# A change to a kernel

A Trainium2 kernel in raw Bass. Each change is traced through the code before it is run; then its result is given, and at the end why.

## The inputs

From the reference program:

~~~python
kernel_name = 'mk_seq_preln_d2_jaxref_r8_0fda52'
~~~

The reference program's inputs, by name, type and shape:

~~~text
L0_attn_x: float32 [2, 1024, 128]
L0_attn_norm_attn_w: float32 [128]
L0_attn_Wq: float32 [128, 128]
L0_attn_Wk: float32 [128, 32]
L0_attn_Wv: float32 [128, 32]
L0_attn_Wo: float32 [128, 128]
L0_attn_qn_w: float32 [8]
L0_attn_kn_w: float32 [8]
L0_attn_ssm_norm_w: float32 [128]
L0_attn_Wx: float32 [128, 320]
L0_attn_Wdt: float32 [64, 128]
L0_attn_bdt: float32 [128]
L0_attn_A_log: float32 [128, 128]
L0_attn_Dp: float32 [128]
L0_attn_Wsel: float32 [128, 128]
L0_attn_bsel: float32 [128]
L0_attn_sel_gate: float32 [128]
L0_attn_Wimp: float32 [128, 128]
L0_attn_bimp: float32 [128]
L0_attn_Wg: float32 [128, 128]
L0_attn_bg: float32 [128]
L0_attn_Wout: float32 [128, 128]
L0_attn_norm_ffn_w: float32 [128]
L0_attn_W1: float32 [128, 1024]
L0_attn_W2: float32 [512, 128]
L0_ffn_scores: float32 [512, 8]
L0_ffn_expert_weights: float32 [512, 2]
L0_ffn_expert_indices: int32 [512, 2]
L0_ffn_w1: float32 [8, 128, 512]
L0_ffn_w2: float32 [8, 512, 128]
L0_ffn_bias: float32 [128]
L1_attn_W_dq: float32 [32, 128]
L1_attn_W_uq: float32 [128, 32]
L1_attn_W_dkv: float32 [32, 128]
L1_attn_W_uk: float32 [128, 32]
L1_attn_W_uv: float32 [128, 32]
L1_attn_W_o: float32 [128, 128]
L1_ffn_w_r1: float32 [128, 32]
L1_ffn_b_r1: float32 [32]
L1_ffn_w_r2: float32 [32, 8]
L1_ffn_b_r2: float32 [8]
L1_ffn_w_h1: float32 [128, 32]
L1_ffn_b_h1: float32 [32]
L1_ffn_w_h2: float32 [32, 1]
L1_ffn_b_h2: float32 [1]
L1_ffn_expert_w1: float32 [8, 256, 64]
L1_ffn_expert_b1: float32 [8, 64]
L1_ffn_expert_w2: float32 [8, 64, 384]
L1_ffn_expert_b2: float32 [8, 384]
L1_ffn_w_s1: float32 [256, 64]
L1_ffn_b_s1: float32 [64]
L1_ffn_w_s2: float32 [64, 384]
L1_ffn_b_s2: float32 [384]
L1_ffn_shared_weight: float32 []
L1_ffn_w_f1: float32 [128, 256]
L1_ffn_b_f1: float32 [256]
L1_ffn_w_f2: float32 [256, 128]
L1_ffn_b_f2: float32 [128]
L1_ffn_integration_weight: float32 [128]
L1_ffn_mu: float32 [128]
~~~

## The kernel

This version passes the check below. Parts that the changes do not touch are left out, as marked.

~~~python
import numpy as np
import concourse.bass as bass
from concourse import mybir
from contextlib import ExitStack, contextmanager
F32 = mybir.dt.float32
BF16 = mybir.dt.bfloat16
I32 = mybir.dt.int32
ALU = mybir.AluOpType
ACT = mybir.ActivationFunctionType
AX = mybir.AxisListType
D = 128
BATCH, SEQ = 2, 1024
T = BATCH * SEQ
BLK = 512
# ... lines 15 to 44 left out
        self.nc, self.ctx = nc, ctx
# ... lines 46 to 54 left out
    def sb(self, name, shape, dt=F32, ctx=None):
        return (ctx or self.ctx).enter_context(self.nc.sbuf_tensor(name, shape, dt))
    def sem(self, name):
        s = self.sem_ctx.enter_context(self.nc.semaphore(name))
        self.sems.append(s)
        return s
# ... lines 61 to 63 left out
        ctx = ExitStack()
# ... lines 65 to 73 left out
        for ctx, _ in self.stale:
# ... lines 75 to 80 left out
    def m(self, name, rows=128, lo=0, n=None):
        o = MOFF[name] + lo
        return self.mats[0:rows, o:o + (MATS[name] - lo if n is None else n)]
    def m_at(self, name, rows, cols=None):
# ... lines 85 to 87 left out
    def c(self, name, rows=128):
# ... lines 89 to 103 left out
def normalise(k, tag, src, ncols, outs, groups=1, eps=1e-5, centre=None):
# ... lines 105 to 107 left out
    with ExitStack() as ctx:
# ... lines 109 to 127 left out
        with nc.Block() as block:
            @block.tensor
            def _(pe):
# ... lines 131 to 141 left out
                for b in range(nb):
# ... lines 143 to 146 left out
                    for j in range(per):
                        jt = b * per + j
                        if groups == 1:
                            lhs = r[:, jt:jt + 1].to_broadcast([128, 128])
                        else:
                            lhs = rx[:, jt * groups:(jt + 1) * groups, :].rearrange("p g d -> p (g d)")
                        last = nc.tensor.matmul(k.bank[4 + b % 2][:, sl(j, TILE)], lhs, k.m("ident"),
                                                start=True, stop=True)
                    last.then_inc(spread, 1)
            @block.scalar
            def _(act):
                for b in range(nb):
                    if centre is not None:
                        act.wait_ge(src_ready, b + 1)
                    nc.scalar.activation(sq[:, sl(b)], src[:, sl(b)], ACT.Square).then_inc(squared, 1)
                act.wait_ge(var_ready, 1)
                nc.scalar.activation(sd[:, :], ve[:, :], ACT.Sqrt).then_inc(sd_ready, 1)
            @block.vector
            def _(dve):
                link = linker(dve, own)
                if centre is not None:
                    for b in range(nb):
                        dve.wait_ge(centred, b + 1)
                        nc.vector.tensor_copy(src[:, sl(b)], k.bank[b][:, :]).then_inc(src_ready, 1)
                dve.wait_ge(stat_done, 1)
                nc.vector.tensor_scalar_add(ve[:, :], stat, eps).then_inc(var_ready, 1)
                dve.wait_ge(sd_ready, 1)
                link(nc.vector.reciprocal(r[:, :], sd[:, :]))
                link(nc.vector.tensor_tensor(t[:, :], r[:, :], r[:, :], ALU.mult))
                link(nc.vector.tensor_tensor(t[:, :], t[:, :], ve[:, :], ALU.mult))
                link(nc.vector.tensor_scalar(t[:, :], t[:, :], -0.5, 1.5, ALU.mult, ALU.add))
                if groups == 1:
                    nc.vector.tensor_tensor(r[:, :], r[:, :], t[:, :], ALU.mult).then_inc(r_ready, 1)
                else:
                    wide = [128, width, HD]
                    nc.vector.tensor_tensor(rx[:, :, :], r[:, :].unsqueeze(2).to_broadcast(wide),
                                            t[:, :].unsqueeze(2).to_broadcast(wide), ALU.mult).then_inc(r_ready, 1)
                if centre is not None:
                    dve.wait_ge(src_ready, nb)
                for b in range(nb):
                    dve.wait_ge(spread, b + 1)
                    for out, w in outs:
                        nc.vector.scalar_tensor_tensor(out[:, sl(b)], src[:, sl(b)], 1.0 if w is None else w,
                                                       k.bank[4 + b % 2][:, :], ALU.mult, ALU.mult)\
                            .then_inc(scaled, 1)
Q_ORDER = [0, 0, 0, 1, 1, 1, 2, 2, 2]
K_ORDER = [0, 1, 2] * 3
def attention(k, tag, q_lin, k_lin, k_heads, v, causal, attn_t, front, units, tok=None, residual=False):
    nc = k.nc
    scale = float(HD) ** -0.5
# ... lines 197 to 203 stand in the diff
    CONSTS = 3 if causal else 1
    RING = 3
    with ExitStack() as ctx:
        qa = [k.sb(f"{tag}_qa{i}", [128, 4, SEQ], BF16, ctx) for i in range(RING)]
        ka = [k.sb(f"{tag}_ka{i}", [128, nk, SEQ], BF16, ctx) for i in range(RING)]
        qu = [k.sb(f"{tag}_qu{i}", [128, 4, SEQ], BF16, ctx) for i in range(2)]
        ku = [k.sb(f"{tag}_ku{i}", [128, nk, BLK], BF16, ctx) for i in range(2)]
        probs = [k.sb(f"{tag}_probs{i}", [128, 2, BLK], F32, ctx) for i in range(4)]
        mx = k.sb(f"{tag}_mx", [128, QT, 4], F32, ctx)
        mneg = k.sb(f"{tag}_mneg", [128, QT, 4], F32, ctx)
        mres = k.sb(f"{tag}_mres", [128, QT, 4], F32, ctx)
        mparts = k.sb(f"{tag}_mparts", [128, QT, 3, 4], BF16, ctx)
        mrow = k.sb(f"{tag}_mrow", [12, 2, BLK], BF16, ctx)
        osb = k.sb(f"{tag}_osb", [128, BLK], F32, ctx)
        rden = k.sb(f"{tag}_rden", [128, 4, 4], F32, ctx)
        if tok is None:
# ... lines 220 to 225 stand in the diff
        scores_exp = [k.bank[4], k.bank[5]]
        out_acc = k.bank[6]
        turned = k.bank[7]
        max_units = []
        for qt in range(QT):
            for j in range(4):
                max_units.append((qt, j, SEQ if not causal else (qt + 1) * TILE))
        exp_units = []
        for qb in range(2):
            for kt in range(QT if not causal else 4 * (qb + 1)):
                c0 = max(0, kt * TILE - qb * BLK) if causal else 0
                for hp in range(2):
                    exp_units.append((qb, kt, hp, c0))
        NM, NE = len(max_units), len(exp_units)
        half_end = [max(s for s, u in enumerate(exp_units) if u[0] == qb) for qb in range(2)]
        MID = half_end[0] + 1
        DUE = MID - 6 if not causal else MID - 5
        cost = [n + 70 for _, _, n in max_units]
        own_from = min(n for n in range(NM + 1) if sum(cost[n:]) * NE <= sum(cost) * (DUE + 1))
        stream = [(0, n) for n in range(own_from, NM)] + [(1, n) for n in range(own_from)]
        places, done, spent = [], 0, 0
        for place in range(2 * NE):
            upto = done
            while upto < NM and spent + cost[stream[upto][1]] / 2 <= sum(cost) * (place + 1) / (2 * NE):
                spent += cost[stream[upto][1]]
                upto += 1
            places.append(stream[done:upto])
            done = upto
        assert done == NM
        first_half = sum(1 for u in max_units if u[0] < QT // 2)
        assert own_from >= first_half
        def slot_of(unit):
# ... lines 258 to 267 stand in the diff
        mturned = [k.sem(f"{tag}_mturned{h}") for h in range(2)]
        mrow_ready = [k.sem(f"{tag}_mrow_ready{h}") for h in range(2)]
        mrow_sent = [k.sem(f"{tag}_mrow_sent{h}") for h in range(2)]
        exp_scored = k.sem(f"{tag}_exp_scored")
        probs_ready = k.sem(f"{tag}_probs_ready")
        pv_done = k.sem(f"{tag}_pv_done")
        osb_ready = k.sem(f"{tag}_osb_ready")
        oturned = k.sem(f"{tag}_oturned")
        normed = k.sem(f"{tag}_normed")
        own_dve = k.sem(f"{tag}_own_dve")
        own_norm = k.sem(f"{tag}_own_norm")
        final_turned = k.sem(f"{tag}_final_turned")
        final_copied = k.sem(f"{tag}_final_copied")
        vst = [k.sb(f"{tag}_vst{i}", [128, QT, nk, 32], F32, ctx) for i in range(2)]
        vst_cleared = k.sem(f"{tag}_vst_cleared")
        vstaged = k.sem(f"{tag}_vstaged")
        first_of = [min(i for i, u in enumerate(units) if u[1] == b) for b in range(2)]
        front.borrow(probs, qa, ka, ident_b, const_ready)
        def load_k(eng, i, j):
            g, b = units[i]
            heads = slice(g, g + 1) if shared else slice(4 * g, 4 * g + 4)
            eng.dma_start(ka[i % RING][HD * j:HD * j + HD, :, :], k_lin[K_ORDER[j], :, heads, sl(b, SEQ)])\
                .then_inc(loaded[i % 2], 16)
        with nc.Block() as block:
            @block.sync
            def _(sp):
                def load_part(i, p):
                    g, b = units[i]
# ... lines 296 to 303 stand in the diff
                        if K_ORDER[j] == p:
                            load_k(sp, i, j)
                        if Q_ORDER[j] == p:
                            sp.dma_start(qa[i % RING][HD * j:HD * j + HD, :, :],
                                         q_lin[Q_ORDER[j], :, 4 * g:4 * g + 4, sl(b, SEQ)]).then_inc(loaded[i % 2], 16)
                def load(i):
                    for p in range(3):
                        load_part(i, p)
                def rows(i, half):
                    sp.wait_ge(mrow_ready[half], i + 1)
                    for p in range(3):
                        sp.dma_start(qa[i % RING][MROW + p:MROW + p + 1, :, sl(half)],
                                     mrow[4 * p:4 * p + 4, half, :]).then_inc(mrow_sent[half], 16)
                def mirror(i):
# ... lines 318 to 352 stand in the diff
                    nc.gpsimd.tensor_copy(mask_kq[:, :], k.m("mask_kq")).then_inc(const_ready, 1)
                    nc.gpsimd.tensor_copy(mask_qk[:, :], k.m("mask_qk")).then_inc(const_ready, 1)
                pool.wait_ge(const_ready, CONSTS)
                for i in range(2):
                    nc.gpsimd.memset(vst[i][:, :, :, :], 0.0).then_inc(vst_cleared, 1)
# ... lines 358 to 368 stand in the diff
                    return 0 if shared else j
# ... lines 370 to 376 stand in the diff
                        hi = min(lo + BLK, w)
                        diag = causal and hi == w
                        if lo == 0:
                            lhs, rhs = qa[i % RING][0:64, j, sl(qt, TILE)], ka[i % RING][0:64, kj(j), 0:hi]
                        else:
                            lhs, rhs = qu[i % 2][64:128, j, sl(qt, TILE)], ku[i % 2][64:128, kj(j), 0:hi - BLK]
                        ins = nc.tensor.matmul(out[:, lo:hi], lhs, rhs, start=True, stop=not diag)
                        if diag:
                            ins = nc.tensor.matmul(out[:, w - TILE:w], ident_b[:, :], mask_qk[:, :], start=False,
                                                   stop=True)
                    ins.then_inc(max_scored, 1)
                def turn_max(i, half):
                    pe.wait_ge(mparts_ready[half], i + 1)
                    if i > 0:
                        pe.wait_ge(normed, 2 * i - 1 + half)
                    for t in range(4):
                        last = nc.tensor.matmul(turned[0:12, sl(t, TILE)],
                                                mparts[:, 4 * half + t, :, :].rearrange("p a j -> p (a j)"),
                                                ident_b[:, :], start=True, stop=True)
                    last.then_inc(mturned[half], 1)
                def exp_unit(i, s):
# ... lines 398 to 403 stand in the diff
                        if i > 0 or s > 0:
                            pe.wait_ge(probs_ready, 2 * (NE * i + s) + jj - 1)
                        j = 2 * hp + jj
                        out = scores_exp[jj]
                        diag = causal and kt // 4 == qb
                        ins = nc.tensor.matmul(out[:, c0:BLK], ka[i % RING][0:KROWS, kj(j), sl(kt, TILE)],
                                               qa[i % RING][0:KROWS, j, qb * BLK + c0:(qb + 1) * BLK], start=True,
                                               stop=not diag)
                        if diag:
                            ins = nc.tensor.matmul(out[:, c0:c0 + TILE], ident_b[:, :], mask_kq[:, :],
                                                   start=False, stop=True)
                        ins.then_inc(exp_scored, 1)
                def pv_quad(i, kt_slot, vstage, part):
                    qb, kt, _, c0 = exp_units[kt_slot]
                    if part == 0:
                        pe.wait_ge(probs_ready, 2 * (NE * i + kt_slot + 2))
                        if kt_slot == 0:
                            pe.wait_ge(vstaged, i + 1)
                        if kt_slot == 0 or kt_slot == MID:
                            pe.wait_ge(osb_ready, 2 * i + qb)
                    mid = (c0 + BLK) // 2
                    cols = slice(c0, mid) if part == 0 else slice(mid, BLK)
                    for j in range(4):
                        last = nc.tensor.matmul(out_acc[32 * j:32 * j + 32, cols], vstage[:, kt, kj(j), :],
                                                probs[(kt_slot + j // 2) % 4][:, j % 2, cols],
                                                start=kt == 0 and part == 0,
                                                stop=kt_slot + 1 == half_end[qb], skip_group_check=True)
                    if part == 1:
                        last.then_inc(pv_done, 2)
                def turn_out(i, qb):
                    pe.wait_ge(osb_ready, 2 * i + qb + 1)
                    pe.wait_ge(normed, 2 * i + qb)
                    if qb == 0:
                        pe.wait_ge(mrow_ready[1], i + 1)
                    elif i + 1 < UNITS:
                        pe.wait_ge(mrow_ready[0], i + 2)
                    for t in range(4):
                        last = nc.tensor.matmul(turned[:, sl(t, TILE)], osb[:, sl(t, TILE)], k.m("ident"),
                                                start=True, stop=True)
                    last.then_inc(oturned, 1)
                def first_pass(i, place):
                    for ahead, n in places[place]:
                        if i + ahead < UNITS:
                            max_unit(i + ahead, n)
                def body(i):
                    for s in range(NE):
                        odd = s % 2 == 1
                        if odd and s > 1:
                            products_with_v = (i, s - 3, vst[i % 2])
# ... lines 453 to 462 left out
                        if s == done_half[0] + 2 and i + 1 < UNITS:
# ... lines 464 to 471 left out
                front.tensor_first(pe)
                pe.wait_ge(const_ready, CONSTS)
                for n in range(own_from):
                    max_unit(0, n)
                    front.tensor_second(pe, n)
                    if n == first_half + 1:
                        turn_max(0, 0)
                for i in range(UNITS):
                    body(i)
                for part in range(2):
                    pv_quad(UNITS - 1, NE - 2, vst[1], part)
                turn_out(UNITS - 1, 1)
# ... lines 484 to 492 left out
            def _(act):
                def rows(i, half):
                    act.wait_ge(mturned[half], i + 1)
                    if i > 0:
                        act.wait_ge(mrow_sent[half], 48 * i)
                    nc.scalar.copy(mrow[:, half, :], turned[0:12, :]).then_inc(mrow_ready[half], 1)
# ... lines 499 to 502 left out
                def body(i):
                    for s in range(NE):
# ... lines 505 to 515 left out
                        if s == 3 and i + 1 < UNITS:
# ... lines 517 to 519 left out
                        if s == done_half[0] + 2 and i + 1 < UNITS:
                            rows(i + 1, 0)
                def stage(i):
# ... lines 523 to 527 left out
                    if i == first_of[b]:
                        front.v_wait(act, b)
                    heads = slice(g, g + 1) if shared else slice(4 * g, 4 * g + 4)
                    nc.scalar.copy(vst[i % 2][:, :, :, 0:HD], v[:, b * QT:(b + 1) * QT, heads, :]).then_inc(vstaged, 1)
                front.scalar_first(act)
                front.scalar_second(act)
                stage(0)
                rows(0, 0)
                front.scalar_third(act)
                for i in range(UNITS):
                    body(i)
                out_copy(UNITS - 1, 1)
# ... lines 540 to 543 left out
            def _(dve):
# ... lines 545 to 566 left out
                def out_norm(i, qb):
# ... lines 568 to 574 left out
                    nc.vector.tensor_tensor(dst, tv[:, :, :, 0:8],
                                            rden[:, :, :].unsqueeze(3).to_broadcast([128, 4, 4, 8]), ALU.mult)\
                        .then_inc(normed, 1)
                def body(i):
                    for s in range(NE):
                        for ahead, n in places[2 * s] + places[2 * s + 1]:
                            if i + ahead < UNITS:
# ... lines 582 to 584 left out
                            if (ahead, n) == (1, first_half - 1) and i + 1 < UNITS:
# ... lines 586 to 590 left out
                front.vector_first(dve)
                for n in range(own_from):
                    take_max(0, n)
                    front.vector_second(dve, n)
                    if n == first_half - 1:
                        combine(0, 0)
                for i in range(UNITS):
                    body(i)
                out_norm(UNITS - 1, 1)
# ... lines 600 to 630 left out
def one(lhs, rhs, rows=slice(0, 128), cols=slice(0, BLK)):
    return [(rows, cols, lhs, rhs, True, True)]
class HybridFront:
    Q_BANK = [0, 2, 1, 3]
    ROT_BANK = [1, 3, 6, 0]
    def __init__(self, k, d, ctx, x_in, consts_in, rest_in, hc, rall, v, work):
# ... lines 637 to 645 left out
        self.tq = k.sb("rope_q", [128, 2, SEQ], ctx=ctx)
# ... lines 647 to 665 left out
        self.hc_dve = k.sem("front_hc_dve")
        self.hc_act = k.sem("front_hc_act")
        self.sqc_ready = k.sem("front_sqc_ready")
        self.stat_c_done = k.sem("front_stat_c_done")
        self.q_made = k.sem("front_q_made")
        self.sqq_ready = k.sem("front_sqq_ready")
        self.k_made = k.sem("front_k_made")
        self.sqk_ready = k.sem("front_sqk_ready")
        self.rot_made = k.sem("front_rot_made")
        self.kr_made = k.sem("front_kr_made")
        self.s_made = k.sem("front_s_made")
        self.y0_ready = k.sem("front_y0_ready")
        self.rall_ready = k.sem("front_rall_ready")
        self.cos_done = k.sem("front_cos_done")
        self.sin_done = k.sem("front_sin_done")
        self.roped = k.sem("front_roped")
        self.spread_made = k.sem("front_spread_made")
        self.unit_ready = k.sem("front_unit_ready")
        self.rest_first = k.sem("front_rest_first")
        self.rest_second = k.sem("front_rest_second")
        self.own_act = k.sem("front_own_act")
        self.own_dve = k.sem("front_own_dve")
        self.v_made = k.sem("front_v_made")
        self.rs_made = k.sem("front_rs_made")
        self.rs_copied = k.sem("front_rs_copied")
        self.v_taken = k.sem("front_v_taken")
        self.part_ready = [[k.sem(f"front_part_ready{h}{p}") for p in range(3)] for h in range(2)]
        self.sent = [[k.sem(f"front_sent{h}{p}") for p in range(3)] for h in range(2)]
    def send(self, sp, h, p):
        sp.wait_ge(self.part_ready[h][p], 2)
        sp.dma_start(self.d["q_lin"][p][:, sl(h, SEQ)], self.qparts[p][:, sl(h, SEQ)]).then_inc(self.sent[h][p], 16)
        sp.wait_ge(self.part_ready[h][p], 3)
        lin = self.d["k_lin"][p, 0:32, sl(h, SEQ)].rearrange("c (n t) -> n c t", n=2)
        sp.dma_start(lin, self.kparts[p][sl(h, 64), :]).then_inc(self.sent[h][p], 16)
    def sync_first(self, sp, load_part):
        k, first = self.k, MOFF["eye96"]
        sp.dma_start(self.tq[:, :, :], self.d["rope_q"]).then_inc(self.tables_in, 16)
        sp.dma_start(self.tk[:, :, :], self.d["rope_k"]).then_inc(self.tables_in, 16)
        sp.dma_start(k.mats[:, first:], self.d["mats"][:, first:]).then_inc(self.rest_in, 16)
        self.send(sp, 0, 0)
        self.send(sp, 0, 1)
        load_part(0, 0)
        self.send(sp, 0, 2)
        load_part(0, 1)
        load_part(0, 2)
    def sync_second(self, sp):
        for p in range(3):
            self.send(sp, 1, p)
# ... lines 714 to 720 stand in the diff
    def v_wait(self, act, b):
        act.wait_ge(self.v_taken, 4)
    def scalar_third(self, act):
        pass
    def gpsimd_second(self, pool):
        nc = self.k.nc
        kr = slice(64, 128)
        for b in (2, 3):
            pool.wait_ge(self.unit_ready, b + 2)
            pool.wait_ge(self.part_ready[1][0], b - 1)
            nc.gpsimd.tensor_tensor(self.q_rest[b], self.q_main[b], self.qparts[0][:, sl(b)], ALU.subtract)\
                .then_inc(self.rest_second, 1)
        pool.wait_ge(self.unit_ready, 6)
        pool.wait_ge(self.part_ready[1][0], 3)
        pool.wait_ge(self.rest_second, 2)
        nc.gpsimd.tensor_tensor(self.k_rest[kr, :], self.k_main[kr, :], self.kparts[0][kr, :], ALU.subtract)\
            .then_inc(self.rest_second, 1)
        for b in (2, 3):
            pool.wait_ge(self.rest_second, 3)
            pool.wait_ge(self.part_ready[1][1], b - 1)
            nc.gpsimd.tensor_tensor(self.qparts[2][:, sl(b)], self.q_rest[b], self.qparts[1][:, sl(b)], ALU.subtract)\
                .then_inc(self.part_ready[1][2], 1)
        pool.wait_ge(self.part_ready[1][2], 2)
        pool.wait_ge(self.part_ready[1][1], 3)
        nc.gpsimd.tensor_tensor(self.kparts[2][kr, :], self.k_rest[kr, :], self.kparts[1][kr, :], ALU.subtract)\
            .then_inc(self.part_ready[1][2], 1)
    def tensor_first(self, pe):
        k, nc = self.k, self.k.nc
        bank, wc = k.bank, self.wc
        def c(b, n):
            pe.wait_ge(self.x_in[b // 2], 16)
            nc.tensor.matmul(bank[n][:, :], k.m("center"), k.x[:, sl(b)], start=True, stop=True)\
                .then_inc(self.c_made, 1)
        def q(b):
            pe.wait_ge(self.x_in[b // 2], 16)
            nc.tensor.matmul(bank[self.Q_BANK[b]][:, :], wc[:, 0:128], k.x[:, sl(b)], start=True, stop=True)\
                .then_inc(self.q_made, 1)
        def rot(b):
            nc.tensor.matmul(bank[self.ROT_BANK[b]][:, :], self.wr[:, 0:128], k.x[:, sl(b)], start=True, stop=True)\
                .then_inc(self.rot_made, 1)
        def narrow(n, h, weights, sem):
            for b in (2 * h, 2 * h + 1):
                last = nc.tensor.matmul(bank[n][sl(b, 32), :], weights, k.x[:, sl(b)], start=True, stop=True)
            last.then_inc(sem, 1)
        def stat_c(n, h):
            pe.wait_ge(self.sqc_ready, 2 * h + 2)
            for b in (2 * h, 2 * h + 1):
                last = nc.tensor.matmul(bank[n][sl(b, 32), :], k.m("stat_c"), self.sqc[b % 2][:, :], start=True,
# ... lines 769 to 958 left out
        rows = slice(0, 64)
# ... lines 960 to 1003 left out
    def vector_second(self, dve, n):
        k, nc = self.k, self.k.nc
        if n == 10:
            dve.wait_ge(self.v_made, 1)
            dve.wait_ge(self.rs_copied, 1)
            for j in range(4):
                nc.vector.tensor_tensor(self.v[:, :, :, :].rearrange("p (b j) g d -> p j b g d", j=4)[:, j],
                                        k.bank[6].rearrange("p (b j g d) -> p j b g d", b=NBLK, j=4, g=KV)[:, j],
                                        self.rs_tok[:, sl(j, 4)].unsqueeze(2).unsqueeze(3)
                                        .to_broadcast([128, NBLK, KV, HD]), ALU.mult)\
# ... lines 1014 to 1016 left out
def hybrid_attention(k, d, x_in, consts_in, rest_in, hc, rall, attn_t):
    with ExitStack() as ctx:
# ... lines 1019 to 1021 left out
        front = HybridFront(k, d, ctx, x_in, consts_in, rest_in, hc, rall, v, work)
        attention(k, "attn0", by_head(d["q_lin"]), by_head(d["k_lin"][:, 0:32]), KV, v, False, attn_t, front,
# ... lines 1024 to 1037 left out
def prepare_scan(k, d, ctx, hc, rall, bt, ct, b_turned, x_turned, xparts, sel, onehot, a_neg):
# ... lines 1039 to 1051 left out
    ones_set = k.sem("prep_ones")
# ... lines 1053 to 1073 left out
    sent = k.sem("prep_sent")
# ... lines 1075 to 1088 left out
    with nc.Block() as block:
        @block.tensor
        def _(pe):
            def product(what, b):
# ... lines 1093 to 1100 left out
                elif what == "z":
                    pe.wait_ge(dr_ready, b + 1)
                    pe.wait_ge(ones_set, 1)
# ... lines 1104 to 1115 left out
                elif what == "r1":
                    rows = sl(b, 32)
                    ins = nc.tensor.matmul(out[:, :], k.m_at("spread_1", rows).to_broadcast([32, 128]), rall[rows, :],
# ... lines 1119 to 1128 left out
            for b in range(NB):
                rows = sl(b, 32)
                nc.tensor.matmul(k.bank[4 + b][:, :], k.m_at("spread_s", rows).to_broadcast([32, 128]), rall[rows, :],
# ... lines 1132 to 1230 left out
        def _(pool):
            nc.gpsimd.memset(dr[R_DT:R_DT + 1, :], 1.0).then_inc(ones_set, 1)
            pool.wait_ge(ones_set, 1)
# ... lines 1234 to 1249 left out
        def _(sp):
            for h in range(2):
                sp.wait_ge(delta_ready, 2 * h + 2)
                sp.dma_start(d["dt_rows"][:, sl(h, SEQ)], delta[:, sl(h, SEQ)]).then_inc(sent, 16)
            for p, ready in enumerate((high_ready, middle_ready, low_ready)):
                sp.wait_ge(ready, NB)
                for g in range(4):
                    sp.dma_start(xparts[32 * p:32 * p + 32, g, :], parts[p][32 * g:32 * g + 32, :]).then_inc(sent, 16)
            sp.wait_ge(sent, 16 * 14)
    k.free_stale()
def scan_states(k, ctx, bt, ct, a_neg, dt_rows, xparts, b_turned, x_turned, sel, onehot, ssm_in):
# ... lines 1261 to 1266 left out
    dt = [k.sb(f"dt{i}", [128, SEQ], ctx=ctx) for i in range(4)]
    da = [k.sb(f"da{i}", [128, SEQ], ctx=ctx) for i in range(4)]
    st = [k.sb(f"st{i}", [128, SEQ], ctx=ctx) for i in range(4)]
    hc = [k.sb(f"hc{i}", [128, SEQ], ctx=ctx) for i in range(8)]
# ... lines 1271 to 1293 left out
    UNITS = 16
    STEPS = D // UNITS
# ... lines 1296 to 1305 left out
    with nc.Block() as block:
        @block.sync
        def _(sp):
            def load(b, jj, n):
                row = dt_rows[bass.ds(32 * (n % 4) + 4 * jj + n // 4, 1), b * SEQ:(b + 1) * SEQ]
                u = UNITS * step_of(b, jj) + n
                after(sp, decay_ready, u - 3, u, 4)
                sp.dma_start(dt[n % 4][:, :], row.to_broadcast([128, SEQ])).then_inc(dt_arrived[n % 4], 16)
            for b in range(2):
                for n in range(UNITS):
                    load(b, 0, n)
                with sp.Fori(1, STEPS) as jj:
                    for n in range(UNITS):
                        load(b, jj, n)
        @block.tensor
        def _(pe):
            def fill(b, jj, n):
                s = step_of(b, jj)
                u = UNITS * s + n
# ... lines 1325 to 1341 left out
                w = sel[:, bass.ds(4 * jj + n // 4, 1)].to_broadcast([96, 128])
                for h in range(2):
                    cols = slice(b * SEQ + h * BLK, b * SEQ + (h + 1) * BLK)
                    last = nc.tensor.matmul(pair[:, h, :], w, xparts[:, n % 4, cols], start=True, stop=True)
                last.then_inc(dtx_spread, 1)
            def reduce(b, jj, jp, h):
                s = step_of(b, jj)
                if h == 0:
                    pe.wait_ge(col_ready, 4 * s + jp + 1)
                    pe.wait_ge(hc_ready, UNITS * s + 4 * jp + 4)
# ... lines 1352 to 1357 left out
            def open_sums():
                for h in range(2):
                    nc.tensor.matmul(y_bank[h][:, :], zero[:, :], zero[:, 0:1].to_broadcast([128, BLK]), start=True,
                                     stop=False, skip_group_check=True)
            def close_sums():
                for h in range(2):
                    last = nc.tensor.matmul(y_bank[h][:, :], zero[:, :], zero[:, 0:1].to_broadcast([128, BLK]),
                                            start=False, stop=True, skip_group_check=True)
                last.then_inc(y_done, 1)
            def step(b, jj, last):
                first = isinstance(jj, int) and jj == 0
                for n in range(UNITS):
# ... lines 1370 to 1382 left out
                    if n + AHEAD < UNITS:
                        fill(b, jj, n + AHEAD)
                    elif not last:
                        fill(b, jj + 1, n + AHEAD - UNITS)
                    elif b == 0:
                        fill(1, 0, n + AHEAD - UNITS)
# ... lines 1389 to 1401 left out
        def _(act):
            nc.scalar.activation(k.warm[:, :], k.m("ident")[0:1, 0:1], ACT.Exp)
            def columns(b, jj):
                s = step_of(b, jj)
                after(act, decay_ready, UNITS * s, s, 1)
# ... lines 1407 to 1413 left out
            def decay(b, jj, n):
                jp, g = n // 4, n % 4
                s = step_of(b, jj)
                u = UNITS * s + n
# ... lines 1418 to 1428 left out
            def step(b, jj):
                columns(b, jj)
                for n in range(UNITS):
# ... lines 1432 to 1439 left out
        def _(dve):
            nc.vector.memset(zero[:, :], 0.0).then_inc(zeroed, 1)
            def unit(b, jj, n):
                s = step_of(b, jj)
                u = UNITS * s + n
                pair = k.pair[PAIR[n]]
                if n in SPREAD:
                    made = spread_index(b, jj, n) + 1
                    dve.wait_ge(dtx_spread, made)
                    b_rows = bt[:, b * SEQ:(b + 1) * SEQ].rearrange("p (h t) -> p h t", h=2)
# ... lines 1450 to 1460 left out
            def take_sums(b):
                dve.wait_ge(y_done, b + 1)
                for h in range(2):
                    cols = slice(b * SEQ + h * BLK, b * SEQ + (h + 1) * BLK)
# ... lines 1465 to 1467 left out
            for b in range(2):
                for n in range(UNITS):
# ... lines 1470 to 1472 left out
                with dve.Fori(1, STEPS) as jj:
                    for n in range(UNITS):
# ... lines 1475 to 1477 left out
        def _(pool):
            def unit(b, jj, n):
                s = step_of(b, jj)
                u = UNITS * s + n
# ... lines 1482 to 1486 left out
                if n == POOLED - 6:
                    pool.wait_ge(now_copied, 2 * s + 2)
                    after(pool, pool_turned, s, s, 1)
                    one_channel = x_now[:, :, POOLED % 4, POOLED // 4:POOLED // 4 + 1].to_broadcast([128, 8, 128])
# ... lines 1491 to 1493 left out
                nc.gpsimd.tensor_tensor(hc[n % 8][:, :], st[n % 4][:, :], ct[:, b * SEQ:(b + 1) * SEQ], ALU.mult)\
                    .then_inc(hc_ready, 1)
            for b in range(2):
                for n in range(UNITS):
                    unit(b, 0, n)
                with pool.Fori(1, STEPS) as jj:
                    for n in range(UNITS):
                        unit(b, jj, n)
class MiddleFront:
    GLU_ORDER = [0, 2, 3, 1]
    CHUNKS = FF0 // 128
    def __init__(self, k, d, ctx, attn_t, ssm_in, v):
# ... lines 1506 to 1517 left out
        self.rows = k.sb("moe_rows", [3 * EXPERTS, MOE_T], BF16, ctx)
# ... lines 1519 to 1567 left out
        self.sent = [[k.sem(f"mid_sent{h}{p}") for p in range(3)] for h in range(2)]
    def borrow(self, probs, qa, ka, ident_b, const_ready):
# ... lines 1570 to 1577 left out
        self.gy0, self.gya, self.norms = (self.attn_t[:, sl(b)] for b in (0, 2, 3))
        self.evac = [self.w1[:, i, :] for i in range(4)]
        self.halves = []
        for slot in (2, 1):
            pieces = [t[slot].rearrange("p h t -> p (h t)")[:, sl(i, SEQ)] for t in (qa, ka) for i in range(4)]
            self.halves.append((pieces[0:3], pieces[4:7]))
        self.ident_b, self.const_ready = ident_b, const_ready
    def part(self, which, p, b):
        return self.halves[b // 2][which][p][:, sl(b % 2)]
    def send(self, sp, h, p):
        sp.wait_ge(self.part_ready[h][p], 4)
        for which, lin in enumerate((self.d["q_lin"], self.d["k_lin"])):
            sp.dma_start(lin[p][:, sl(h, SEQ)], self.halves[h][which][p]).then_inc(self.sent[h][p], 16)
    def sync_first(self, sp, load_part):
        d = self.d
        sp.dma_start(self.idx_i[:, :, :], d["moe_idx"]).then_inc(self.small_in, 16)
        sp.dma_start(self.wgt[:, :, :], d["moe_wgt"]).then_inc(self.small_in, 16)
        sp.dma_start(self.w1[:, :, :], d["moe_w1"]).then_inc(self.moe_in, 16)
        sp.dma_start(self.w2[:, :, :, :], d["moe_w2"]).then_inc(self.moe_in, 16)
        for p in range(3):
            self.send(sp, 1, p)
        for p in range(3):
            load_part(0, p)
    def sync_second(self, sp):
        for p in range(3):
            self.send(sp, 0, p)
    def gpsimd_first(self, pool):
        k, nc = self.k, self.k.nc
        self.k.clear_stale(pool)
        done = 0
        for b in blocks(T):
            if b:
                nc.gpsimd.tensor_scalar_add(k.x[:, sl(b)], k.x[:, sl(b)], k.c("moe_bias")).then_inc(self.based, 1)
                pool.wait_ge(self.based, b)
            pool.wait_ge(self.x1_ready, b + 1)
            nc.gpsimd.tensor_tensor(k.x[:, sl(b)], k.x[:, sl(b)], k.hn[:, sl(b)], ALU.add).then_inc(self.base_ready, 1)
    def gpsimd_second(self, pool):
        nc = self.k.nc
        steps = [(b, which) for b in (1, 0) for which in range(2)]
        for n, (b, which) in enumerate(steps):
            pool.wait_ge(self.evac_ready, n + 1)
            pool.wait_ge(self.part_ready[0][0], n + 1)
            nc.gpsimd.tensor_tensor(self.evac[n], self.evac[n], self.part(which, 0, b), ALU.subtract)\
                .then_inc(self.rest_pool, 1)
            if n:
                self.low(pool, n - 1, *steps[n - 1])
        self.low(pool, 3, *steps[3])
    def low(self, pool, n, b, which):
        pool.wait_ge(self.rest_pool, n + 1)
# ... lines 1627 to 1635 stand in the diff
    def group_stats(self, n, members):
        nc, k = self.k.nc, self.k
        for i, slot in enumerate(members):
            last = nc.tensor.matmul(k.bank[n][sl(i, 32), :], k.m("mean128").to_broadcast([128, 32]), self.csq[slot],
                                    start=True, stop=True, skip_group_check=True)
        last.then_inc(self.group_made, 1)
    def group_spread(self, pe, i, n):
        nc, k = self.k.nc, self.k
        rows = sl(i, 32)
        nc.tensor.matmul(k.bank[n][:, :], k.m_at("spread_f", rows).to_broadcast([32, 128]), self.norms[rows, :],
                         start=True, stop=True).then_inc(self.spread_made, 1)
    def project(self, pe, b, nq, nk, nv):
        nc, k = self.k.nc, self.k
        x = k.hn[:, sl(b)]
        nc.tensor.matmul(k.bank[nq][:, :], self.fold[:, 0:128], x, start=True, stop=True).then_inc(self.proj_made, 1)
        nc.tensor.matmul(k.bank[nk][:, :], self.wkv[:, 0:128], x, start=True, stop=True).then_inc(self.proj_made, 1)
        for j in range(4):
            last = nc.tensor.matmul(k.bank[nv][:, sl(j, TILE)], k.hn[:, sl(4 * b + j, TILE)], self.wkv[:, 128:256],
                                    start=True, stop=True)
        last.then_inc(self.proj_made, 1)
    def tensor_first(self, pe):
        k, nc = self.k, self.k.nc
        bank, order, NC = k.bank, self.GLU_ORDER, self.CHUNKS
        def merge(b):
            nc.tensor.matmul(bank[b][:, :], k.m("Wo"), self.attn_t[:, sl(b)], start=True, stop=False)
            nc.tensor.matmul(bank[b][:, :], k.m("Wout"), self.ssm_in[:, sl(b)], start=False, stop=True)\
                .then_inc(self.merged, 1)
        def stat(b):
            pe.wait_ge(self.squared, b + 1)
            nc.tensor.matmul(bank[4 + b][:, :], k.m("mean128").to_broadcast([128, 128]), self.sq[b % 2], start=True,
                             stop=True).then_inc(self.stat_made, 1)
        merge(0)
        merge(1)
        stat(0)
        merge(2)
        stat(1)
        merge(3)
        stat(2)
        stat(3)
        def up(n):
            b, c = order[n // NC], n % NC
            if c == 0:
                pe.wait_ge(self.xf_ready, b + 1)
            if n == 0:
                pe.wait_ge(self.x1_ready, NBLK)
            if n >= 2:
                pe.wait_ge(self.glu_ready, n - 1)
            xf = self.attn_t[:, sl(b)]
            nc.tensor.matmul(bank[n % 2][:, :], k.m("W1", lo=c * 128, n=128), xf, start=True, stop=True)
# ... lines 1685 to 1747 left out
        def weights(e):
# ... lines 1749 to 1754 left out
            nc.tensor.matmul(bank[4 + e % 2][:, :], self.pick[:, e:e + 1].to_broadcast([3 * EXPERTS, 128]),
# ... lines 1756 to 1817 left out
    def scalar_first(self, act):
# ... lines 1819 to 1832 left out
        def centred_square(i, n, slot):
# ... lines 1834 to 1836 left out
            nc.scalar.activation(self.csq[slot], bank[n][:, :], ACT.Square).then_inc(self.csq_ready, 1)
# ... lines 1838 to 1907 left out
        for which in range(2):
# ... lines 1909 to 1913 left out
        for which in range(2):
# ... lines 1915 to 1919 left out
    def vector_first(self, dve):
# ... lines 1921 to 1936 left out
        def token_weights():
            nt = MOE_T // TILE
            shape = [128, nt, EXPERTS]
            iota = k.m("iota8").unsqueeze(1).to_broadcast(shape)
            dve.wait_ge(self.small_in, 32)
            link(nc.vector.tensor_copy(self.idx[:, :, :], self.idx_i[:, :, :]))
            for c in range(2):
                link(nc.vector.tensor_tensor(self.tmp[:, :, c, :], self.idx[:, :, c:c + 1].to_broadcast(shape), iota,
                                             ALU.is_equal))
                link(nc.vector.tensor_tensor(self.tmp[:, :, c, :], self.tmp[:, :, c, :],
                                             self.wgt[:, :, c:c + 1].to_broadcast(shape), ALU.mult))
# ... lines 1948 to 1967 left out
        def keep(i, n, slot):
            dve.wait_ge(self.csq_ready, i + 1)
            nc.vector.tensor_copy(self.c_kept[slot], bank[n][:, :]).then_inc(self.c_copied, 1)
# ... lines 1971 to 1977 left out
        def normed(i, n, out, slot, sem):
            dve.wait_ge(self.spread_made, i + 1)
            dve.wait_ge(self.c_copied, 3 if i < 3 else 5)
            nc.vector.tensor_tensor(out, self.c_kept[slot], bank[n][:, :], ALU.mult).then_inc(sem, 1)
# ... lines 1982 to 2052 left out
def latent_layer(k, d, attn_t, ssm_in):
    with ExitStack() as ctx:
        v = k.sb("v1", [128, NT, HEADS, HD], ctx=ctx)
        front = MiddleFront(k, d, ctx, attn_t, ssm_in, v)
        attention(k, "attn1", by_head(d["q_lin"]), by_head(d["k_lin"]), HEADS, v, True, attn_t, front,
# ... lines 2058 to 2118 left out
def route(k, ctx, masks, mixw, picks, shared_w):
# ... lines 2120 to 2136 left out
    b_r2 = k.m("b_r2").unsqueeze(1).to_broadcast([128, NT, EXPERTS])
# ... lines 2138 to 2143 left out
    with nc.Block() as block:
        @block.vector
        def _(dve):
            link = linker(dve, own)
            shape = [128, NT, EXPERTS]
            iota = k.m("iota8").unsqueeze(1).to_broadcast(shape)
            for c in range(2):
                link(nc.vector.tensor_reduce(best[:, :, c], lg[:, :, :], AX.X, ALU.max))
                link(nc.vector.tensor_tensor(t8[:, :, :], lg[:, :, :], best[:, :, c:c + 1].to_broadcast(shape),
# ... lines 2153 to 2155 left out
                if c == 0:
                    link(nc.vector.tensor_tensor(t8[:, :, :], idx[:, :, 0:1].to_broadcast(shape), iota, ALU.is_equal))
# ... lines 2158 to 2160 left out
            for c in range(2):
                for copy in range(3):
                    nc.vector.tensor_tensor(tok[:, :, c, sl(copy, EXPERTS)], idx[:, :, c:c + 1].to_broadcast(shape),
                                            iota, ALU.is_equal)
            nc.vector.tensor_copy(sel[:, :, :], k.m("ident", PICK_ROWS, n=EXPERTS).unsqueeze(2)
                                  .to_broadcast([PICK_ROWS, EXPERTS, EH]))
            link(nc.vector.tensor_reduce(weight_rows[:, :], k.m("ident", PICK_ROWS, lo=3 * EXPERTS, n=3), AX.X,
                                         ALU.add))
            nc.vector.tensor_copy(sel_w[:, :], weight_rows[:, :].to_broadcast([PICK_ROWS, 128]))
# ... lines 2170 to 2214 left out
def refine(k, ctx, xi, masks, mixw, picks, shared_w, w2, b2w, half_b, hb2, arrived, y):
# ... lines 2216 to 2275 left out
    with nc.Block() as block:
        @block.tensor
        def _(pe):
# ... lines 2279 to 2326 left out
            def halt_third(u):
                pe.wait_ge(halt_hid, 3 * u + 2)
                nc.tensor.matmul(k.bank[7][:, :], k.m("w_h2", 32).to_broadcast([32, 128]), hh[:, :], start=True,
# ... lines 2330 to 2540 left out
def build_program(nc, d, y):
    with ExitStack() as ctx:
        k = Core(nc, ctx)
        scratch = {}
        for name, rows in (("q", HEADS), ("k", HEADS)):
# ... lines 2546 to 2552 left out
        with nc.Block() as block:
# ... lines 2554 to 2558 left out
            def _(sp):
                for h in range(2):
                    sp.dma_start(k.x[:, sl(h, SEQ)], d["x"][:, sl(h, SEQ)]).then_inc(x_in[h], 16)
# ... lines 2562 to 2579 left out
def constants():
# ... lines 2581 to 2601 left out
    ang = np.arange(SEQ, dtype=np.float32)[None] * inv_freq.astype(np.float32)[i % 4][:, None]
# ... lines 2603 to 2605 left out
def lay_out(inp):
# ... lines 2607 to 2641 left out
    put("one", np.ones(128, np.float32))
# ... lines 2643 to 2664 left out
def kernel(**inputs):
# ... lines 2666 to 2676 left out
    return r.results[0]["out_y"].T.reshape(BATCH, SEQ, D).copy()
~~~

## The check

Each version is built for the chip and then run in the instruction-level simulator with its race detector on. The run must end, and the outputs must be finite and agree with the reference within bounds. A version can fail by a data race, a semaphore race, a deadlock, NaN or inf, wrong values, a read of memory that it has not written, or a refusal by the build. The simulator fills memory that was never written with NaN and refuses most reads of bytes that still belong to an earlier tile.

## Change 1, to the kernel above

~~~diff
--- before.py
+++ after.py
@@ -197,7 +197,7 @@
     shared = k_heads == GROUPS
     nk = 1 if shared else 4
     ROWS = 9 * HD
-    MROW = 96
+    MROW = ROWS
     KROWS = MROW + 3
     QT = SEQ // TILE
     UNITS = 2 * GROUPS
@@ -220,6 +220,7 @@
             tok = k.sb(f"{tag}_tok", [128, T], F32, ctx)
         attn_tok = tok[:, :].rearrange("p (t m) -> p t m", m=HEADS * HD)
         ident_b = k.sb(f"{tag}_identb", [128, 128], BF16, ctx)
+        ones = k.sb(f"{tag}_ones", [3, SEQ], BF16, ctx)
         mask_kq = k.sb(f"{tag}_maskkq", [128, 128], BF16, ctx)
         mask_qk = k.sb(f"{tag}_maskqk", [128, 128], BF16, ctx)
         scores_max = [p.rearrange("p h t -> p (h t)") for p in k.pair[0:2]]
@@ -258,10 +259,10 @@
             return next(p for p in range(2 * NE) if unit in places[p]) // 2
         done_half = [slot_of((1, first_half - 1)), slot_of((0, NM - 1))]
         loaded = [k.sem(f"{tag}_loaded{i}") for i in range(2)]
-        mirrored = k.sem(f"{tag}_mirrored")
+        mirrored = [k.sem(f"{tag}_mirrored{i}") for i in range(2)]
         const_ready = k.sem(f"{tag}_const")
-        q_cleared = [k.sem(f"{tag}_q_cleared{i}") for i in range(RING)]
-        k_cleared = [k.sem(f"{tag}_k_cleared{i}") for i in range(RING)]
+        ones_set = k.sem(f"{tag}_ones_set")
+        ones_in = [k.sem(f"{tag}_ones_in{i}") for i in range(RING)]
         max_scored = k.sem(f"{tag}_max_scored")
         max_taken = k.sem(f"{tag}_max_taken")
         mparts_ready = [k.sem(f"{tag}_mparts_ready{h}") for h in range(2)]
@@ -296,8 +297,10 @@
                     if i == first_of[b]:
                         sp.wait_ge(front.sent[b][p], 32)
                     if i < RING and p == 0:
-                        sp.wait_ge(q_cleared[i], 1)
-                        sp.wait_ge(k_cleared[i], 2)
+                        front.before_ring(sp, i)
+                        sp.wait_ge(ones_set, 1)
+                        sp.dma_start(ka[i][MROW:KROWS, :, :], ones[:, :].unsqueeze(1).to_broadcast([3, nk, SEQ]))\
+                            .then_inc(ones_in[i], 16)
                     elif p == 0:
                         sp.wait_ge(exp_scored, 2 * NE * (i - RING + 1))
                     for j in range(9):
@@ -318,35 +321,32 @@
                     sp.wait_ge(loaded[i % 2], 18 * 16 * (i // 2 + 1))
                     if i >= 2:
                         sp.wait_ge(max_taken, NM * (i - 1))
-                    sp.dma_start(qu[i % 2][64:128, :, :], qa[i % RING][0:64, :, :]).then_inc(mirrored, 16)
-                    sp.dma_start(ku[i % 2][64:128, :, :], ka[i % RING][0:64, :, BLK:SEQ]).then_inc(mirrored, 16)
+                    sp.dma_start(qu[i % 2][64:128, :, :], qa[i % RING][0:64, :, :]).then_inc(mirrored[i % 2], 16)
+                    sp.dma_start(ku[i % 2][64:128, :, :], ka[i % RING][0:64, :, BLK:SEQ]).then_inc(mirrored[i % 2], 16)
                 front.sync_first(sp, load_part)
                 mirror(0)
-                rows(0, 0)
                 if first_of[1 - units[0][1]] == 1:
+                    rows(0, 0)
                     front.sync_second(sp)
                     load(1)
+                    mirror(1)
                 else:
                     load(1)
+                    mirror(1)
+                    rows(0, 0)
                     front.sync_second(sp)
                 for i in range(UNITS):
-                    if i + 1 < UNITS:
+                    if 0 < i < UNITS - 1:
                         mirror(i + 1)
+                    rows(i, 1)
                     if i + 2 < UNITS:
                         load(i + 2)
-                    rows(i, 1)
                     if i + 1 < UNITS:
                         rows(i + 1, 0)
             @block.gpsimd
             def _(pool):
-                def clear(i):
-                    nc.gpsimd.memset(ka[i][64:MROW, :, :], 0.0).then_inc(k_cleared[i], 1)
-                    pool.wait_ge(k_cleared[i], 1)
-                    nc.gpsimd.memset(ka[i][MROW:KROWS, :, :], 1.0).then_inc(k_cleared[i], 1)
-                    pool.wait_ge(k_cleared[i], 2)
-                    nc.gpsimd.memset(qa[i][64:KROWS, :, :], 0.0).then_inc(q_cleared[i], 1)
-                    pool.wait_ge(q_cleared[i], 1)
-                clear(0)
+                nc.gpsimd.memset(ones[:, :], 1.0).then_inc(ones_set, 1)
+                pool.wait_ge(ones_set, 1)
                 front.gpsimd_first(pool)
                 nc.gpsimd.tensor_copy(ident_b[:, :], k.m("ident")).then_inc(const_ready, 1)
                 if causal:
@@ -358,11 +358,7 @@
                     pool.wait_ge(vst_cleared, 2 * i + 1)
                     nc.gpsimd.memset(vst[i][:, :, :, HD:HD + 1], 1.0).then_inc(vst_cleared, 1)
                     pool.wait_ge(vst_cleared, 2 * i + 2)
-                front.before_ring(pool, 1)
-                clear(1)
                 front.gpsimd_second(pool)
-                front.before_ring(pool, 2)
-                clear(2)
             @block.tensor
             def _(pe):
                 def kj(j):
@@ -370,7 +366,7 @@
                 def max_unit(i, n):
                     qt, j, w = max_units[n]
                     if n == 0:
-                        pe.wait_ge(mirrored, 32 * (i + 1))
+                        pe.wait_ge(mirrored[i % 2], 32 * (i // 2 + 1))
                     pe.wait_ge(max_taken, NM * i + max(n - 1, 0))
                     out = scores_max[n % 2]
                     for lo in range(0, w, BLK):
@@ -398,6 +394,8 @@
                     qb, kt, hp, c0 = exp_units[s]
                     if s == 0:
                         pe.wait_ge(mrow_sent[0], 48 * (i + 1))
+                        if i < RING:
+                            pe.wait_ge(ones_in[i], 16)
                     if s == MID:
                         pe.wait_ge(mrow_sent[1], 48 * (i + 1))
                     for jj in range(2):
@@ -714,7 +712,7 @@
         sp.wait_ge(self.rest_in, 16)
     def gpsimd_first(self, pool):
         pool.wait_ge(self.consts_in, 32)
-    def before_ring(self, pool, slot):
+    def before_ring(self, sp, slot):
         pass
     def borrow(self, probs, qa, ka, ident_b, const_ready):
         pass
@@ -1627,9 +1625,9 @@
         pool.wait_ge(self.part_ready[0][1], n + 1)
         self.k.nc.gpsimd.tensor_tensor(self.part(which, 2, b), self.evac[n], self.part(which, 1, b), ALU.subtract)\
             .then_inc(self.part_ready[0][2], 1)
-    def before_ring(self, pool, slot):
-        for p in range(3):
-            pool.wait_ge(self.sent[2 - slot][p], 32)
+    def before_ring(self, sp, slot):
+        for p in range(3 if slot else 0):
+            sp.wait_ge(self.sent[2 - slot][p], 32)
     def centre(self, pe, n, b):
         nc, k = self.k.nc, self.k
         nc.tensor.matmul(k.bank[n][:, :], k.m("center"), k.x[:, sl(b)], start=True, stop=True).then_inc(self.c_made, 1)
~~~

### Trace

1. The diff in order.
- Constants: `MROW = 96` becomes `MROW = ROWS`, and `KROWS` follows.
- Allocation: new `ones` [3, SEQ] BF16.
- Semaphores: `mirrored` becomes a pair. `q_cleared` and `k_cleared` (six) go; `ones_set` and three `ones_in` come.
- `load_part`: two waits on cleared slots become `before_ring(sp, i)`, a wait on `ones_set`, and a DMA of ones into `ka[i][MROW:KROWS]`.
- Sync queue: `mirror(1)` moves ahead of the loop, `rows(0, 0)` moves, and in the loop `rows(i, 1)` precedes `load(i + 2)`.
- GpSimd: `clear` goes for all three slots; one memset of `ones` comes.
- PE: `max_unit` waits on `mirrored[i % 2]`; `exp_unit` waits on `ones_in[i]` for i below 3.
- Both `before_ring` methods now take the sync engine.

2. Numbers. `tv[:, :, :, 0:8]` is scaled per head, and 9*HD is the row count, so HD = 8, ROWS = 72, MROW = 72, KROWS = 75. The old clear, from partition 64, was there because rows 72 to 95 had to be zero. Are any rows of the new operand unwritten? `exp_unit` reads `ka[...][0:KROWS]` and `qa[...][0:KROWS]`, which is 0 to 74. The nine loads write `HD * j` to `HD * j + HD`, j = 0..8, which is rows 0 to 71 of both. Rows 72 to 74 of `ka` come from the ones DMA. Rows 72 to 74 of `qa` come from `rows`, one part per p, one half of the columns per call. Every row is covered without the zeros.

3. Does a matmul reach the second half of `qa` rows 72..74 too early? The rhs columns are `qb * BLK + c0` to `(qb + 1) * BLK`, so qb = 0 uses only half 0, held by `mrow_sent[0]` at 48*(i+1). From `MID` on, half 1 is held by `mrow_sent[1]`. `max_unit` reads only `[0:64]`, and the mirrors copy only 0:64. Nothing reads a row 72+ before its writer.

4. Operand legality. The compute access to the slots starts at partition 0 in `exp_unit` and spans 75 rows, a contraction below 128. Only DMAs touch a start of 72. The memset is on `ones[:, :]`, start 0. The ones DMA has dim 0 of three partitions on both sides, later dims inside the partition, and the source repeats through a step of 0; the Trainium skill's DMA page lets a source repeat. Shapes are [3, nk, SEQ] on both sides for nk = 1 and nk = 4, and no dtype changes, so the sync queue may issue it.

5. Ones over the ring. Slot 0, 1 and 2 are filled at i = 0, 1, 2. Unit 3 uses slot 0: its loads write 0 to 71 only, so rows 72 to 74 stay ones. PE waited `ones_in[0]` at unit 0, and it issues in order, so unit 3 needs no new wait. Each `ones_in[i]` gets one increment of 16 and its wait asks the full 16. The source is held by `ones_set` on the sync queue.

6. Borrowed slots. `MiddleFront.borrow` builds `halves[0]` from slot 2 and `halves[1]` from slot 1. Can the ones DMA or load(1) overwrite data still being sent? `before_ring(sp, 1)` waits `sent[1][p]` at 32 for three p; each `send` gives two DMAs of 16, so 32 is both complete. Slot 2 waits `sent[0][p]`. The index `2 - slot` gives 1 and 0, which matches. The third send waits `part_ready[0][2]` at 4, which follows all four `low` calls, so pool's reads of slot 2 are finished too. Slot 0: `range(3 if slot else 0)` waits nothing; the printed borrow takes slots 2 and 1, and the old `clear(0)` wrote slot 0's upper rows before the front began. Lines 1570 to 1577 are left out.

7. The pool loses the wait on `sent[1]` before `gpsimd_second`. Does that expose anything? Its steps wait `evac_ready`, `part_ready[0][0]` and `part_ready[0][1]`, and write `evac` (in w1) and part 2 of half 0, in slot 2. None of these bytes belongs to half 1, so no printed access depended on the old wait.

8. Can the waits move into a cycle? `load_part(0, 0)` in `MiddleFront.sync_first` comes after all three `send(sp, 1, p)`, and pool sets ones first. Unit 1 in the else branch: `load(1)` needs `sent[1]`, already issued, then `mirror(1)` needs `loaded[1]` at 288 = 18*16, given by those eighteen DMAs. Then `rows(0, 0)` waits on the scalar copy, which follows `turn_max(0, 0)`, which needs only mirror(0). `sync_second` follows, as it followed `rows(0, 0)` before. In the first branch `load(1)` follows `sync_second`, so a wait on the other batch's sends is met. For slot 2, `sent[0]` is issued in either branch before the loop's load(2).

9. The loop. i = 0: no mirror; `rows(0, 1)` waits half 1 of unit 0, whose maxima run in body(0) after `rows(0, 0)`; load(2); `rows(1, 0)` waits maxima of unit 1, whose mirror is already issued. i = 1: mirror(2) waits `max_taken` at NM, reached in body(0); `rows(1, 1)`; load(3) waits `exp_scored` at 2*NE, unit 0 finished. i = 6: mirror(7), load skipped, `rows(7, 0)`. i = 7: only `rows(7, 1)`. Mirrors 0 to 7 are each issued once. load(i+2) waits for unit i-1's scores, already behind `rows(i, 1)`, so moving it later adds no cycle.

10. Semaphore races. mirror(0) and mirror(1) may be in flight together; the split pair keeps two DMAs of 16 per semaphore, waited at 32*(i//2+1). mirror(2) increments `mirrored[0]` only after `max_taken` reaches NM, by which time PE has passed its wait of 32. `loaded[1]` receives load(3) after the same queue passed mirror(1)'s wait at 288. Each order holds by the issuing engine's own waits.

11. Buffer reuse. mirror(1) early writes `qu[1]` and `ku[1]`, first used there; `borrow` receives only probs, qa, ka. mirror(2) overwrites `qu[0]` after all unit 0 maxima are taken. The rows of unit 3 into slot 0 follow load(3), held by unit 0's scores.

12. Space. `ones` adds 2 KiB per partition; the total cannot be formed from the printed lines. Semaphores fall by one, 7 removed and 6 added.

13. Weighing. No printed access is left unordered and no cycle appears. The riskiest new access is the ones DMA and load(1) on slot 1 while its halves are being sent, closed by `sp.wait_ge(self.sent[2 - slot][p], 32)`. The residue is the hidden borrow lines and the unknown space total. The forecast is a pass.

Verdict before the run: it passes the check (chance of passing: 87 in 100).

### Result

The version passed the check. It also gave the right result on a Trainium2 chip.

## Why change 1 passed

A near version failed with a semaphore race:

~~~text
SemaphoreRace: PE (I-11234) waits for semaphore $153 attn1_mirrored >= 32, which can be met by SP (I-10578) (incremented it to 16), SP (I-10579) (incremented it to 32) and also by SP (I-10604) (incremented it to 48), SP (I-10605) (incremented it to 64): on hardware the wait may pass after either.
~~~

From that version to this one:

~~~diff
--- before.py
+++ after.py
@@ -260,5 +260,5 @@
         done_half = [slot_of((1, first_half - 1)), slot_of((0, NM - 1))]
         loaded = [k.sem(f"{tag}_loaded{i}") for i in range(2)]
-        mirrored = k.sem(f"{tag}_mirrored")
+        mirrored = [k.sem(f"{tag}_mirrored{i}") for i in range(2)]
         const_ready = k.sem(f"{tag}_const")
         ones_set = k.sem(f"{tag}_ones_set")
@@ -322,6 +322,6 @@
                     if i >= 2:
                         sp.wait_ge(max_taken, NM * (i - 1))
-                    sp.dma_start(qu[i % 2][64:128, :, :], qa[i % RING][0:64, :, :]).then_inc(mirrored, 16)
-                    sp.dma_start(ku[i % 2][64:128, :, :], ka[i % RING][0:64, :, BLK:SEQ]).then_inc(mirrored, 16)
+                    sp.dma_start(qu[i % 2][64:128, :, :], qa[i % RING][0:64, :, :]).then_inc(mirrored[i % 2], 16)
+                    sp.dma_start(ku[i % 2][64:128, :, :], ka[i % RING][0:64, :, BLK:SEQ]).then_inc(mirrored[i % 2], 16)
                 front.sync_first(sp, load_part)
                 mirror(0)
@@ -367,5 +367,5 @@
                     qt, j, w = max_units[n]
                     if n == 0:
-                        pe.wait_ge(mirrored, 32 * (i + 1))
+                        pe.wait_ge(mirrored[i % 2], 32 * (i // 2 + 1))
                     pe.wait_ge(max_taken, NM * i + max(n - 1, 0))
                     out = scores_max[n % 2]
~~~

The place most likely to break was the earlier `mirror(1)`. It is now issued before the loop. In the `else` branch nothing on the sync queue between the two mirrors waits for `mirror(0)`'s two DMAs to complete, so four mirror DMAs can be in flight at once; in the first branch `rows(0, 0)` still stands between them.

With one semaphore, the first unit's PE wait for 32 could be met by increments from either pair. The near version's message says this: `attn1_mirrored >= 32` can be met by I-10578 and I-10579 (to 16 and 32) and also by I-10604 and I-10605 (to 48 and 64). PE could then read `qu[0]` or `ku[0]` before they landed.

This version increments `mirrored[i % 2]` and waits `pe.wait_ge(mirrored[i % 2], 32 * (i // 2 + 1))`, so unit 0 and unit 1 count apart. Within one semaphore, `mirror(2)` first waits `sp.wait_ge(max_taken, NM * (i - 1))`, which is NM; unit 0's maxima lie behind PE's wait for 32, so that wait has passed before the third pair is issued.

The rule comes from the message and from the DMA skill page, which asks for one semaphore per in-flight slot because engine completions of a later DMA can fill the count. The kernel before the change kept a single semaphore safely: there `mirror(i + 1)` stood in the loop, after `rows(i, 0)`, whose `mrow_ready[0]` lies behind unit i's wait.

The trace in hindsight. Step 10 decided it: it names mirror(0) and mirror(1) in flight together and the split pair. Step 12 says "Semaphores fall by one, 7 removed and 6 added". Removed are `mirrored` and six cleared semaphores, 7; added are two `mirrored`, `ones_set` and three `ones_in`, 6, so the count holds. Step 9 is false in a detail: it says that unit 0's half 1 maxima run in body(0), but PE's loop over `range(own_from)` goes past `first_half`, so the first of them run before the bodies. The last of them do run in body(0), so its conclusion stands. Step 11 says that `borrow` receives only probs, qa and ka; the call also passes `ident_b` and `const_ready`, but not `qu` or `ku`, so its point stands too.

Step 6 left lines 1570 to 1577 open, and step 12 the space total; the pass settles both for this build. Step 8 rests partly on left-out front code for the scalar and PE order.

To carry over. When a DMA is moved earlier so that two pairs on one semaphore can be in flight, check that a wait for the first pair alone can be met only by that pair, for example through separate semaphores or a wait that orders the later issue.
